# A change to a kernel

A Trainium2 kernel in Tile. Each change is traced through the code before it is run; then its result is given, and at the end why.

## The inputs

From the reference program:

~~~python
kernel_name = 'mk_recurrent_d4_jaxref_r8_f5cb34'
~~~

The reference program's inputs, by name, type and shape:

~~~text
L0_attn_X: float32 [2, 1024, 128]
L0_attn_Wq: float32 [2048, 128]
L0_attn_Wk: float32 [2048, 128]
L0_attn_Wv: float32 [2048, 128]
L0_attn_Wo: float32 [128, 2048]
L0_attn_lambda_q1: float32 [8, 128]
L0_attn_lambda_k1: float32 [8, 128]
L0_attn_lambda_q2: float32 [8, 128]
L0_attn_lambda_k2: float32 [8, 128]
L0_attn_rms_scale: float32 [256]
L0_ffn_w1_w: float32 [512, 128]
L0_ffn_w1_s: float32 [512]
L0_ffn_w2_w: float32 [512, 128]
L0_ffn_w2_s: float32 [512]
L0_ffn_h1_w: float32 [512, 512]
L0_ffn_h1_s: float32 [512]
L0_ffn_h2_w: float32 [512, 512]
L0_ffn_h2_s: float32 [512]
L0_ffn_w3_w: float32 [128, 512]
L0_ffn_w3_s: float32 [128]
L1_attn_W_qkv: float32 [384, 128]
L1_attn_W_o: float32 [128, 128]
L1_ffn_gate_w: float32 [8, 128]
L1_ffn_expert_w1: float32 [8, 128, 256]
L1_ffn_expert_w2: float32 [8, 256, 128]
L1_ffn_ln_gamma: float32 [128]
L1_ffn_ln_beta: float32 [128]
L2_attn_attn_circuit_params: float32 [16, 8]
L2_attn_ffn_circuit_params: float32 [16]
L2_attn_w1: float32 [512, 16]
L2_attn_b1: float32 [512]
L2_attn_w2: float32 [128, 512]
L2_attn_b2: float32 [128]
L2_attn_gamma1: float32 [128]
L2_attn_beta1: float32 [128]
L2_attn_gamma2: float32 [128]
L2_attn_beta2: float32 [128]
L2_ffn_gate_w: float32 [16, 128]
L2_ffn_Wg: float32 [16, 512, 128]
L2_ffn_Wu: float32 [16, 512, 128]
L2_ffn_Wd: float32 [16, 128, 512]
L2_ffn_Sg: float32 [256, 128]
L2_ffn_Su: float32 [256, 128]
L2_ffn_Sd: float32 [128, 256]
L3_attn_W1: float32 [128, 384]
L3_attn_b1: float32 [384]
L3_attn_W2: float32 [128, 128]
L3_attn_b2: float32 [128]
L3_ffn_kernel: float32 [128, 128]
L3_ffn_bias: float32 [128]
L3_ffn_a: float32 [128, 16]
L3_ffn_b: float32 [16, 128]
~~~

## The kernel

This version passes the check below. Parts that the changes do not touch are left out, as marked.

~~~python
import math
from contextlib import ExitStack
import numpy as np
import concourse.bass as bass
from concourse import mybir
from concourse.masks import make_identity
from concourse._compat import with_exitstack
F32 = mybir.dt.float32
BF16 = mybir.dt.bfloat16
I32 = mybir.dt.int32
AF = mybir.ActivationFunctionType
ALU = mybir.AluOpType
AX = mybir.AxisListType
PSUM = bass.MemoryType.PSUM
P = 128
B, S, D = 2, 1024, 128
NT = B * S // P
NG = NT // 4
EPS = 1e-5
H0, DH0, FF0 = 8, 128, 512
LAMBDA_INIT = 0.8 - 0.6 * math.exp(-0.3 * 1)
H1, DK, WIN = 16, 8, 64
E1, FF1 = 8, 256
KW = 192
NQ, FF2 = 16, 512
E2, I2, IS2 = 16, 512, 256
CAP = int(B * S * 2.0 / E2)
NEG_BIG = 1e10
QMAX = 7.0
RANK = 16
PV = {}
for _n, _w in (("rms", 2), ("w1_s", 4), ("w2_s", 4), ("h1_s", 4), ("h2_s", 4), ("b1", 4), ("bq", 4), ("bk", 4)):
    PV[_n] = (sum(w for _, w in PV.values()), _w)
BV = ("w3_s", "ln_g", "ln_b", "g1", "be1", "b2", "g2", "be2", "bv", "b2o")
WM = {}
for _n, _w in (
    ("qk1", 1024), ("v1", 128), ("o1", 128), ("gate1", E1),
    ("w2_2", 512), ("gate2", E2), ("sh", 768),
    ("qk3", 1024), ("v3", 128), ("o3", 128), ("kern", 128), ("lora_a", RANK),
):
    WM[_n] = (sum(w for _, w in WM.values()), _w)
NPV = sum(w for _, w in PV.values())
NWM = sum(w for _, w in WM.values())
class Ctx:
    pass
def copy_on(nc, which, out, in_):
    if which:
        nc.scalar.copy(out, in_)
    else:
        nc.vector.tensor_copy(out, in_)
def rsqrt(k, pool, out, in_, n):
    k.nc.gpsimd.tensor_tensor(out, in_, k.neg_half[:, :n], ALU.pow)
def normalise(k, pool, src, dst, gamma=None, beta=None, tag="ln"):
    nc = k.nc
    st = pool.tile([P, 4, 6], F32, tag=tag + "st", name="st")
    mv = pool.tile([P, 4, 2], F32, tag=tag + "mv", name="mv")
    ve = pool.tile([P, 4], F32, tag=tag + "ve", name="ve")
    rs = pool.tile([P, 4], F32, tag=tag + "rs", name="rs")
# ... lines 59 to 70 left out
def layernorm_in(k, li):
    nc, tc = k.nc, k.tc
    with (
        tc.tile_pool(name=f"ln{li}", bufs=3) as pool,
        tc.tile_pool(name=f"lnp{li}", bufs=4, space=PSUM) as pp,
    ):
        for g in range(NG):
            sl = slice(4 * g, 4 * g + 4)
            normalise(k, pool, k.x[:, sl, :], k.xn[:, sl, :])
            pt = pp.tile([P, 4, P], F32, tag="pt", name=f"pt{li}_{g}")
# ... lines 81 to 83 left out
def gate_residual(k, pool, t0, n, g, out=None):
    nc = k.nc
    sl = slice(t0, t0 + n)
    nc.gpsimd.tensor_tensor(g, g, k.s[:, sl, :], ALU.mult)
    nc.gpsimd.tensor_tensor(k.x[:, sl, :], k.x[:, sl, :], g, ALU.add)
    if out is not None:
        nc.sync.dma_start(out[:, sl, :], k.x[:, sl, :])
def l0_attention(k):
    nc, tc = k.nc, k.tc
    scaling = 1.0 / math.sqrt(DH0)
    with ExitStack() as ctx:
        wp = ctx.enter_context(tc.tile_pool(name="a0w", bufs=2))
        qkv = ctx.enter_context(tc.tile_pool(name="a0qkv", bufs=2))
        ep = ctx.enter_context(tc.tile_pool(name="a0e", bufs=2))
        tp = ctx.enter_context(tc.tile_pool(name="a0t", bufs=2))
        up = ctx.enter_context(tc.tile_pool(name="a0u", bufs=1))
        sp = ctx.enter_context(tc.tile_pool(name="a0s", bufs=4))
        p_sc = ctx.enter_context(tc.tile_pool(name="a0psc", bufs=2, space=PSUM))
        p_tr = ctx.enter_context(tc.tile_pool(name="a0ptr", bufs=2, space=PSUM))
        p_mm = ctx.enter_context(tc.tile_pool(name="a0pmm", bufs=2, space=PSUM))
        prod = sp.tile([P, 2, H0], F32, tag="prod", name="prod", bufs=1)
        nc.vector.tensor_tensor(prod, k.lam_in[:, 0::2, :], k.lam_in[:, 1::2, :], ALU.mult)
        pl = p_mm.tile([P, 512], F32, tag="mm", name="pl")
# ... lines 107 to 109 left out
        lam = sp.tile([P, 2, H0], F32, tag="lam", name="lam", bufs=1)
        nc.scalar.activation(lam.rearrange("p a h -> p (a h)"), pl[:, : 2 * H0], AF.Exp)
        neglam = sp.tile([P, H0], F32, tag="neglam", name="neglam", bufs=1)
        nc.vector.tensor_tensor(neglam, lam[:, 1, :], lam[:, 0, :], ALU.subtract)
        nc.vector.tensor_scalar(neglam, neglam, -LAMBDA_INIT, None, ALU.add)
        rms = sp.tile([P, 2], F32, tag="rms", name="rms", bufs=1)
        nc.vector.tensor_scalar(rms, k.pv("rms"), 1.0 - LAMBDA_INIT, None, ALU.mult)
        for h in range(H0):
            w = wp.tile([P, 3, 256], F32, tag="w", name=f"w0_{h}")
            nc.sync.dma_start(w, k.i["l0_qkv"][h].rearrange("p (a e) -> p a e", a=3))
            wo = wp.tile([P, 2, D], F32, tag="wo", name=f"wo0_{h}")
            nc.sync.dma_start(wo, k.i["l0_o"][h].rearrange("p (c d) -> p c d", c=2))
            for b in range(B):
                u = f"{h}_{b}"
                qT = qkv.tile([P, 2, S], F32, tag="qT", name=f"qT{u}")
                kT = qkv.tile([P, 2, S], F32, tag="kT", name=f"kT{u}")
                v = qkv.tile([P, 8, 256], F32, tag="v", name=f"v{u}")
                for m in range(2):
                    for n in range(2):
                        src = k.xnT[:, b * S + n * 512 : b * S + (n + 1) * 512]
                        pq = p_mm.tile([P, 512], F32, tag="mm", name=f"pq{u}_{m}{n}")
                        nc.tensor.matmul(pq, lhsT=w[:, 0, m * P : (m + 1) * P], rhs=src, start=True, stop=True)
                        nc.scalar.activation(qT[:, m, n * 512 : (n + 1) * 512], pq, AF.Copy, scale=scaling)
                        pk = p_mm.tile([P, 512], F32, tag="mm", name=f"pk{u}_{m}{n}")
                        nc.tensor.matmul(pk, lhsT=w[:, 1, m * P : (m + 1) * P], rhs=src, start=True, stop=True)
                        nc.vector.tensor_copy(kT[:, m, n * 512 : (n + 1) * 512], pk)
                for t in range(4):
                    pv = p_mm.tile([P, 2, 256], F32, tag="mm", name=f"pv{u}_{t}")
# ... lines 138 to 143 left out
                for hf in range(2):
                    uh = f"{u}_{hf}"
                    aT = tp.tile([P, 8, 512], F32, tag="aT", name=f"aT{uh}")
                    s1 = sp.tile([P, 4], F32, tag="s1", name=f"s1{uh}")
                    s2 = sp.tile([P, 4], F32, tag="s2", name=f"s2{uh}")
                    for qi in range(4):
                        q0 = hf * 512 + qi * P
                        e = []
                        for m in range(2):
                            ps = p_sc.tile([P, S], F32, tag="sc", name=f"sc{uh}_{qi}{m}")
# ... lines 154 to 161 left out
                            nm = sp.tile([P, 1], F32, tag=f"nm{m}", name=f"nm{uh}_{qi}{m}")
                            nc.vector.tensor_reduce(nm, ps, AX.X, ALU.max, negate=True)
                            em = ep.tile([P, S], F32, tag=f"e{m}", name=f"e{uh}_{qi}{m}")
# ... lines 165 to 167 left out
                        c = sp.tile([P, 1], F32, tag="c", name=f"c{uh}_{qi}")
# ... lines 169 to 173 left out
                        for a in range(2):
                            pt = p_tr.tile([P, 4, P], F32, tag="tr", name=f"tr{uh}_{qi}{a}")
# ... lines 176 to 179 left out
                    uT = up.tile([P, 2, 512], F32, tag="uT", name=f"uT{uh}")
                    sq = up.tile([P, 2, 512], F32, tag="sq", name=f"sq{uh}")
                    for d in range(2):
                        pu = p_mm.tile([P, 512], F32, tag="mm", name=f"pu{uh}_{d}")
# ... lines 184 to 189 left out
                    pm = p_mm.tile([P, 512], F32, tag="mm", name=f"pm{uh}")
                    po = p_mm.tile([P, 4, D], F32, tag="mm", name=f"po{uh}")
# ... lines 192 to 208 left out
                    fa = sp.tile([P, 4], F32, tag="fa", name=f"fa{uh}")
                    nc.vector.scalar_tensor_tensor(fa, s1, EPS, s1, ALU.mult, ALU.mult)
                    fv = sp.tile([P, 4], F32, tag="fv", name=f"fv{uh}")
                    nc.vector.scalar_tensor_tensor(fv, pm[:, 0:4], 1.0 / (2 * DH0), fa, ALU.mult, ALU.add)
                    f = sp.tile([P, 4], F32, tag="f", name=f"f{uh}")
# ... lines 214 to 222 left out
def l0_ffn(k, wf):
    nc, tc = k.nc, k.tc
    w12, hw, w3 = wf
    with (
        tc.tile_pool(name="f0", bufs=2) as pool,
        tc.tile_pool(name="f0t", bufs=3) as tmp,
        tc.tile_pool(name="f0p", bufs=8, space=PSUM) as pp,
    ):
        cur = pool.tile([P, 4, B * S], F32, tag="h", name="h0")
        for g in range(NG):
            cols = slice(g * 512, (g + 1) * 512)
            for j in range(4):
                pa = pp.tile([P, 512], F32, tag="mm", name=f"f0a{g}_{j}")
                nc.tensor.matmul(pa, lhsT=w12[:, 0, j * P : (j + 1) * P], rhs=k.xnT[:, cols], start=True, stop=True)
                pb = pp.tile([P, 512], F32, tag="mm", name=f"f0b{g}_{j}")
                nc.tensor.matmul(pb, lhsT=w12[:, 1, j * P : (j + 1) * P], rhs=k.xnT[:, cols], start=True, stop=True)
                a = tmp.tile([P, 512], F32, tag="a", name=f"f0s{g}_{j}")
                nc.scalar.activation(a, pa, AF.Silu, scale=k.pv("w1_s", j))
                nc.vector.scalar_tensor_tensor(cur[:, j, cols], pb, k.pv("w2_s", j), a, ALU.mult, ALU.mult)
        for l, sc in enumerate(("h1_s", "h2_s")):
            nxt = pool.tile([P, 4, B * S], F32, tag="h", name=f"h{l + 1}")
            for g in range(NG):
                cols = slice(g * 512, (g + 1) * 512)
                for j in range(4):
                    ph = pp.tile([P, 512], F32, tag="mm", name=f"f0h{l}_{g}_{j}")
# ... lines 248 to 253 left out
        for g in range(NG):
            po = pp.tile([P, 4, D], F32, tag="mm", name=f"f0o{g}")
# ... lines 256 to 261 left out
            y = tmp.tile([P, 4, D], F32, tag="y", name=f"f0y{g}")
# ... lines 263 to 265 left out
def l1_attention(k):
# ... lines 267 to 269 left out
    with ExitStack() as ctx:
        big = ctx.enter_context(tc.tile_pool(name="a1b", bufs=1))
        wk = ctx.enter_context(tc.tile_pool(name="a1w", bufs=2))
        ep = ctx.enter_context(tc.tile_pool(name="a1e", bufs=3))
        sp = ctx.enter_context(tc.tile_pool(name="a1s", bufs=4))
        p_sc = ctx.enter_context(tc.tile_pool(name="a1psc", bufs=2, space=PSUM))
        p_tr = ctx.enter_context(tc.tile_pool(name="a1ptr", bufs=2, space=PSUM))
        p_o = ctx.enter_context(tc.tile_pool(name="a1po", bufs=1, space=PSUM))
        p_m = ctx.enter_context(tc.tile_pool(name="a1pm", bufs=1, space=PSUM))
        masks = []
        for o in (0, half, 2 * half):
            m = big.tile([P, 2, KW], F32, tag=f"m{o}", name=f"mask{o}")
# ... lines 282 to 294 left out
        qT = big.tile([P, 4, B * S], F32, tag="qT", name="q1T")
        kT = big.tile([P, 4, B * S], F32, tag="kT", name="k1T")
        w = k.wm("qk1").rearrange("p (a g c) -> p a g c", a=2, g=4)
        for n in range(NG):
            cols = slice(n * 512, (n + 1) * 512)
            for g in range(4):
                pq = p_sc.tile([P, 2, 512], F32, tag="sc", name=f"q1p{n}_{g}")
# ... lines 302 to 305 left out
        for t in range(NT):
# ... lines 307 to 311 left out
            pv = p_m.tile([P, 2, D], F32, tag="m", name=f"v1p{t}")
            nc.tensor.matmul(pv[:, 0, :], lhsT=k.xnT[:, kc : kc + P], rhs=k.wm("v1"), start=True, stop=True)
            v = wk.tile([P, 3, D], F32, tag="v", name=f"v1_{t}")
# ... lines 315 to 322 left out
            po = p_o.tile([P, D], F32, tag="o", name=f"o1p{t}")
            ssum = sp.tile([P, H1], F32, tag="ss", name=f"ss{t}")
            for u in range(4):
                gg, ip = divmod(u, 2)
                ps = p_sc.tile([P, 4, 256], F32, tag="sc", name=f"sc1_{t}_{u}")
# ... lines 328 to 342 left out
                e = ep.tile([P, 2, 2, KW], F32, tag="e", name=f"e1_{t}_{u}")
# ... lines 344 to 351 left out
                nm = sp.tile([P, 4], F32, tag="nm", name=f"nm1_{t}_{u}")
# ... lines 353 to 363 left out
                pa = p_tr.tile([P, 4, P], F32, tag="tr", name=f"ta{t}_{u}")
# ... lines 365 to 367 left out
                pb = p_tr.tile([P, 2, P], F32, tag="tr", name=f"tb{t}_{u}")
                for ii in range(2):
                    nc.tensor.transpose(pb[:, ii, :], ep2[:, ii, P : 2 * P], k.ident)
                ea = ep.tile([P, 4, P], F32, tag="ea", name=f"ea{t}_{u}")
                nc.scalar.copy(ea, pa)
                eb = ep.tile([P, 2, P], F32, tag="eb", name=f"eb{t}_{u}")
# ... lines 374 to 380 left out
            rs = sp.tile([P, H1], F32, tag="rs", name=f"rs{t}")
            nc.vector.reciprocal(rs, ssum)
            o = wk.tile([P, H1, DK], F32, tag="o", name=f"o1_{t}")
# ... lines 384 to 387 left out
def attention_out(k, pool, pp, o, w, t, bias):
    nc = k.nc
    pt = pp.tile([P, P], F32, tag="m", name=f"aot{t}")
    nc.tensor.transpose(pt, o.rearrange("p h d -> p (h d)"), k.ident)
    oT = pool.tile([P, P], F32, tag="oT", name=f"aoT{t}")
    nc.scalar.copy(oT, pt)
    py = pp.tile([P, D], F32, tag="m", name=f"aoy{t}")
    nc.tensor.matmul(py, lhsT=oT, rhs=w, start=True, stop=True)
    if bias is None:
        nc.vector.tensor_copy(k.s[:, t, :], py)
    else:
        nc.vector.tensor_tensor(k.s[:, t, :], py, bias, ALU.add)
def softmax_parts(k, pool, pl, n):
    nc = k.nc
    mx = pool.tile([P, NT], F32, tag="gmx", name="gmx")
    nc.vector.tensor_reduce(mx, pl, AX.X, ALU.max)
    d = pool.tile([P, NT, n], F32, tag="gd", name="gd")
    nc.vector.tensor_tensor(d, pl, mx[:, :, None].to_broadcast([P, NT, n]), ALU.subtract)
    e = pool.tile([P, NT, n], F32, tag="ge", name="ge")
    nc.scalar.activation(e, d, AF.Exp)
    r = pool.tile([P, NT], F32, tag="gr", name="gr")
    nc.vector.tensor_reduce(r, e, AX.X, ALU.add)
    nc.vector.reciprocal(r, r)
    return d, e, r
def gate_logits(k, pp, w, n):
    nc = k.nc
    pl = pp.tile([P, NT, n], F32, tag="mm", name="gl")
    for t in range(NT):
        nc.tensor.matmul(pl[:, t, :], lhsT=k.xnT[:, t * P : (t + 1) * P], rhs=w, start=True, stop=True)
    return pl
def l1_ffn(k, w1, w2):
    nc, tc = k.nc, k.tc
    with (
        tc.tile_pool(name="f1g", bufs=1) as gp,
        tc.tile_pool(name="f1h", bufs=2) as hp,
        tc.tile_pool(name="f1t", bufs=3) as tmp,
        tc.tile_pool(name="f1p", bufs=8, space=PSUM) as pp,
    ):
        pl = gate_logits(k, pp, k.wm("gate1"), E1)
        d, e, r = softmax_parts(k, gp, pl, E1)
        rev = gp.tile([P, E1], F32, tag="rev", name="rev")
# ... lines 429 to 431 left out
        cand = gp.tile([P, NT, E1], F32, tag="cand", name="cand")
        nc.vector.tensor_scalar(cand, d, 0.0, None, ALU.is_ge)
        nc.vector.tensor_tensor(cand, cand, rev[:, None, :].to_broadcast([P, NT, E1]), ALU.mult)
        first = gp.tile([P, NT], F32, tag="first", name="first")
        nc.vector.tensor_reduce(first, cand, AX.X, ALU.max)
        wt = gp.tile([P, NT, E1], F32, tag="wt", name="wt")
        nc.vector.tensor_tensor(wt, cand, first[:, :, None].to_broadcast([P, NT, E1]), ALU.is_equal)
        tv = gp.tile([P, NT], F32, tag="tv", name="tv")
# ... lines 440 to 443 left out
        acc = gp.tile([P, NT, D], F32, tag="acc", name="acc1")
        for ex in range(E1):
            h = hp.tile([P, 2, B * S], F32, tag="h", name=f"h1_{ex}")
            for n in range(NG):
                cols = slice(n * 512, (n + 1) * 512)
                for c in range(2):
                    ph = pp.tile([P, 512], F32, tag="mm", name=f"f1h{ex}_{n}_{c}")
# ... lines 451 to 454 left out
            for n in range(NG):
                py = pp.tile([P, 4, D], F32, tag="mm", name=f"f1y{ex}_{n}")
# ... lines 457 to 468 left out
        for n in range(NG):
            y = tmp.tile([P, 4, D], F32, tag="y", name=f"f1z{n}")
# ... lines 471 to 473 left out
def accumulate(k, acc, py, w, first):
    if first:
        k.nc.vector.tensor_scalar(acc, py, w, None, ALU.mult)
    else:
        k.nc.vector.scalar_tensor_tensor(acc, py, w, acc, ALU.mult, ALU.add)
def cosine(k, pool, out, in_, n, tag):
    nc = k.nc
    big = 1.5 * 2.0**23
    hi = float(np.float32(6.28125))
    lo = 2.0 * math.pi - hi
    kk = pool.tile([P, n], F32, tag=tag, name="kk")
    nc.vector.tensor_scalar(kk, in_, 1.0 / (2.0 * math.pi), 0.25, ALU.mult, ALU.add)
    nc.vector.tensor_scalar(kk, kk, big, big, ALU.add, ALU.subtract)
    nc.vector.scalar_tensor_tensor(out, kk, -hi, in_, ALU.mult, ALU.add)
    nc.vector.scalar_tensor_tensor(out, kk, -lo, out, ALU.mult, ALU.add)
    nc.vector.tensor_scalar(out, out, -4.712388, 1.5707961, ALU.max, ALU.min)
    nc.scalar.activation(out, out, AF.Sin, bias=k.half_pi)
def l2_attention(k):
    nc, tc = k.nc, k.tc
    with (
        tc.tile_pool(name="a2", bufs=1) as pool,
        tc.tile_pool(name="a2t", bufs=2) as tmp,
        tc.tile_pool(name="a2p", bufs=3, space=PSUM) as pp,
        tc.tile_pool(name="a2q", bufs=2, space=PSUM) as pq,
    ):
        x1 = pool.tile([P, NT, D], F32, tag="x1", name="x1")
        q = pool.tile([P, NT, NQ], F32, tag="q", name="q2")
        qT = pool.tile([NQ, B * S], F32, tag="qT", name="q2T")
        h = pool.tile([P, 4, B * S], F32, tag="h", name="h2")
        for n in range(NG):
            sl = slice(4 * n, 4 * n + 4)
            c = tmp.tile([P, 4, D], F32, tag="c", name=f"c2_{n}")
# ... lines 506 to 513 left out
        qi = pool.tile([P, NT, NQ], F32, tag="qi", name="q2i")
# ... lines 515 to 520 left out
        for n in range(NG):
            pt = pq.tile([NQ, 4, P], F32, tag="t", name=f"q2t{n}")
# ... lines 523 to 525 left out
        for n in range(NG):
            cols = slice(n * 512, (n + 1) * 512)
            for j in range(4):
                ph = pp.tile([P, 512], F32, tag="mm", name=f"h2p{n}_{j}")
# ... lines 530 to 532 left out
        for n in range(NG):
            sl = slice(4 * n, 4 * n + 4)
            py = pp.tile([P, 4, D], F32, tag="mm", name=f"y2p{n}")
# ... lines 536 to 541 left out
            y = tmp.tile([P, 4, D], F32, tag="y", name=f"y2_{n}")
# ... lines 543 to 545 left out
def choose_tokens(k, pool, pp, p):
    nc = k.nc
    thr = pool.tile([P, E2], I32, tag="thr", name="thr")
    nc.vector.memset(thr, 0)
    def flat(a):
        return a.rearrange("p t e -> p (t e)")
    def count(mask, name):
        pc = pp.tile([P, NT, E2], F32, tag="sel", name=f"pc{name}")
        nc.tensor.matmul(flat(pc), lhsT=k.ones_h, rhs=flat(mask), start=True, stop=True)
        c = pool.tile([P, E2], F32, tag="cnt", name=f"cnt{name}", bufs=2)
        nc.vector.tensor_reduce(c, pc.rearrange("p t e -> p e t"), AX.X, ALU.add)
        return pc, c
    for bit in range(29, -1, -1):
        cand = pool.tile([P, E2], I32, tag="cnd", name=f"cnd{bit}", bufs=2)
        nc.vector.tensor_scalar(cand, thr, 1 << bit, None, ALU.bitwise_or)
        mask = pool.tile([P, NT, E2], BF16, tag="msk", name=f"msk{bit}", bufs=2)
# ... lines 562 to 564 left out
        _, c = count(mask, str(bit))
        inc = pool.tile([P, E2], I32, tag="inc", name=f"inc{bit}", bufs=2)
# ... lines 567 to 569 left out
    gt = pool.tile([P, NT, E2], BF16, tag="gt", name="gt")
    nc.vector.tensor_tensor(gt, p, tb, ALU.is_gt)
    eq = pool.tile([P, NT, E2], BF16, tag="eq", name="eq")
    nc.vector.tensor_tensor(eq, p, tb, ALU.is_equal)
    _, ngt = count(gt, "gt")
    need = pool.tile([P, E2], F32, tag="need", name="need")
    nc.vector.tensor_scalar(need, ngt, -1.0, float(CAP), ALU.mult, ALU.add)
    tot, _ = count(eq, "eq")
    before = pool.tile([P, NT, E2], F32, tag="bef", name="before")
# ... lines 579 to 581 left out
    pb = pp.tile([P, NT, E2], F32, tag="sel", name="pbef")
# ... lines 583 to 587 left out
    wt = pool.tile([P, NT, E2], F32, tag="wt", name="wt2")
    nc.vector.tensor_tensor(wt, before, p, ALU.mult)
    return wt
def l2_ffn(k):
    nc, tc = k.nc, k.tc
    with (
        tc.tile_pool(name="f2g", bufs=1) as gp,
        tc.tile_pool(name="f2w", bufs=3) as wp,
        tc.tile_pool(name="f2h", bufs=2) as hp,
        tc.tile_pool(name="f2t", bufs=3) as tmp,
        tc.tile_pool(name="f2p", bufs=4, space=PSUM) as pp,
        tc.tile_pool(name="f2y", bufs=2, space=PSUM) as py_,
        tc.tile_pool(name="f2s", bufs=2, space=PSUM) as ps_,
    ):
        pl = gate_logits(k, pp, k.wm("gate2"), E2)
        _, e, r = softmax_parts(k, gp, pl, E2)
        nc.vector.tensor_tensor(e, e, r[:, :, None].to_broadcast([P, NT, E2]), ALU.mult)
        wt = choose_tokens(k, gp, ps_, e)
        acc = gp.tile([P, NT, D], F32, tag="acc", name="acc2")
        for ex in range(-1, E2):
# ... lines 608 to 610 left out
            else:
                w = wp.tile([P, 3 * I2], F32, tag="w", name=f"w2_{ex}")
                nc.sync.dma_start(w, k.i["l2_e"][ex])
            w = w.rearrange("p (a c d) -> p a c d", a=3, d=P)
            h = hp.tile([P, 4, B * S], F32, tag="h", name=f"h2_{ex}")
            for n in range(NG):
                cols = slice(n * 512, (n + 1) * 512)
                for j in range(nj):
                    pg = pp.tile([P, 512], F32, tag="mm", name=f"f2g{ex}_{n}_{j}")
                    nc.tensor.matmul(pg, lhsT=w[:, 0, j, :], rhs=k.xnT[:, cols], start=True, stop=True)
                    pu = pp.tile([P, 512], F32, tag="mm", name=f"f2u{ex}_{n}_{j}")
                    nc.tensor.matmul(pu, lhsT=w[:, 1, j, :], rhs=k.xnT[:, cols], start=True, stop=True)
                    a = tmp.tile([P, 512], F32, tag="a", name=f"f2a{ex}_{n}_{j}")
                    nc.scalar.activation(a, pg, AF.Gelu)
                    nc.vector.tensor_tensor(h[:, j, cols], pu, a, ALU.mult)
            for n in range(NG):
                py = py_.tile([P, 4, D], F32, tag="y", name=f"f2y{ex}_{n}")
# ... lines 628 to 642 left out
        for n in range(NG):
            y = tmp.tile([P, 4, D], F32, tag="y", name=f"f2z{n}")
            nc.scalar.activation(y, acc[:, 4 * n : 4 * n + 4, :], AF.Silu)
            gate_residual(k, tmp, 4 * n, 4, y)
def l3_attention(k):
    nc, tc = k.nc, k.tc
    scale = 1.0 / math.sqrt(DK)
    with ExitStack() as ctx:
        big = ctx.enter_context(tc.tile_pool(name="a3b", bufs=1))
        wk = ctx.enter_context(tc.tile_pool(name="a3w", bufs=2))
        ep = ctx.enter_context(tc.tile_pool(name="a3e", bufs=3))
        sp = ctx.enter_context(tc.tile_pool(name="a3s", bufs=4))
        p_sc = ctx.enter_context(tc.tile_pool(name="a3psc", bufs=2, space=PSUM))
        p_tr = ctx.enter_context(tc.tile_pool(name="a3ptr", bufs=2, space=PSUM))
        p_o = ctx.enter_context(tc.tile_pool(name="a3po", bufs=1, space=PSUM))
        p_m = ctx.enter_context(tc.tile_pool(name="a3pm", bufs=1, space=PSUM))
        causal = big.tile([P, P], F32, tag="causal", name="causal")
        nc.gpsimd.memset(causal, 0.0)
        nc.gpsimd.affine_select(
            out=causal, in_=causal, compare_op=ALU.is_ge, fill=-NEG_BIG, base=0, pattern=[[-1, P]], channel_multiplier=1
        )
        qT = big.tile([P, 4, B * S], F32, tag="qT", name="q3T")
        kT = big.tile([P, 4, B * S], F32, tag="kT", name="k3T")
        v = big.tile([P, NT, D], F32, tag="v", name="v3")
        w = k.wm("qk3").rearrange("p (a g c) -> p a g c", a=2, g=4)
        bq = sp.tile([P, 4], F32, tag="bq", name="bq", bufs=1)
        nc.vector.tensor_scalar(bq, k.pv("bq"), scale, None, ALU.mult)
        for n in range(NG):
            cols = slice(n * 512, (n + 1) * 512)
            for g in range(4):
                pq = p_sc.tile([P, 2, 512], F32, tag="sc", name=f"q3p{n}_{g}")
# ... lines 674 to 676 left out
                nc.vector.tensor_scalar(kT[:, g, cols], pq[:, 1, :], k.pv("bk", g), None, ALU.add)
            pv = p_tr.tile([P, 4, D], F32, tag="tr", name=f"v3p{n}")
# ... lines 679 to 683 left out
            nc.vector.tensor_tensor(
                v[:, 4 * n : 4 * n + 4, :], pv, k.bv("bv")[:, None, :].to_broadcast([P, 4, D]), ALU.add
            )
        for t in range(NT):
            b, qt = divmod(t, S // P)
            L = (qt + 1) * P
            ns = 2 if L <= 512 else 1
            qc = slice(t * P, (t + 1) * P)
            po = p_o.tile([P, D], F32, tag="o", name=f"o3p{t}")
            ssum = sp.tile([P, H1], F32, tag="ss", name=f"ss3_{t}")
            for h0 in range(0, H1, ns):
                ps = p_sc.tile([P, ns, 1024 // ns], F32, tag="sc", name=f"sc3_{t}_{h0}")
                for j in range(ns):
                    g, i = divmod(h0 + j, 4)
                    for c0 in range(0, L, 512):
                        c1 = min(c0 + 512, L)
                        nc.tensor.matmul(
                            ps[:, j, c0:c1],
                            lhsT=qT[32 * i : 32 * i + DK, g, qc],
                            rhs=kT[32 * i : 32 * i + DK, g, b * S + c0 : b * S + c1],
                            start=True,
                            stop=True,
                        )
                nc.vector.tensor_tensor(
                    ps[:, :, L - P : L], ps[:, :, L - P : L], causal[:, None, :].to_broadcast([P, ns, P]), ALU.add
                )
                nm = sp.tile([P, ns], F32, tag="nm", name=f"nm3_{t}_{h0}")
                nc.vector.tensor_reduce(nm, ps[:, :, 0:L], AX.X, ALU.max, negate=True)
                e = ep.tile([P, ns, L], F32, tag="e", name=f"e3_{t}_{h0}")
                for j in range(ns):
                    nc.scalar.activation(
                        e[:, j, :],
                        ps[:, j, 0:L],
                        AF.Exp,
                        bias=nm[:, j : j + 1],
                        accum_out=ssum[:, h0 + j : h0 + j + 1],
                    )
                eT = ep.tile([P, ns * (qt + 1), P], F32, tag="eT", name=f"eT3_{t}_{h0}")
                ef = e.rearrange("p s (a c) -> p (s a) c", c=P)
                nblk = ns * (qt + 1)
                for a0 in range(0, nblk, 4):
                    na = min(4, nblk - a0)
                    pt = p_tr.tile([P, na, P], F32, tag="tr", name=f"tr3_{t}_{h0}_{a0}")
                    for a in range(na):
                        nc.tensor.transpose(pt[:, a, :], ef[:, a0 + a, :], k.ident)
                    copy_on(nc, (a0 // 4 + h0 // ns) % 2, eT[:, a0 : a0 + na, :], pt)
                for j in range(ns):
                    hc = slice((h0 + j) * DK, (h0 + j + 1) * DK)
                    for a in range(qt + 1):
                        nc.tensor.matmul(
                            po[:, hc],
                            lhsT=eT[:, j * (qt + 1) + a, :],
                            rhs=v[:, b * 8 + a, hc],
                            start=(a == 0),
                            stop=(a == qt),
                        )
            rs = sp.tile([P, H1], F32, tag="rs", name=f"rs3_{t}")
            nc.vector.reciprocal(rs, ssum)
            o = wk.tile([P, H1, DK], F32, tag="o", name=f"o3_{t}")
            nc.vector.tensor_tensor(
                o, po.rearrange("p (h d) -> p h d", h=H1), rs[:, :, None].to_broadcast([P, H1, DK]), ALU.mult
            )
            attention_out(k, wk, p_m, o, k.wm("o3"), t, k.bv("b2o"))
def l3_ffn(k, out):
    nc, tc = k.nc, k.tc
    big = 1.5 * 2.0**23
    with (
        tc.tile_pool(name="f3", bufs=1) as pool,
        tc.tile_pool(name="f3t", bufs=4) as tmp,
        tc.tile_pool(name="f3p", bufs=6, space=PSUM) as pp,
    ):
        w = k.wm("kern")
        am = pool.tile([P, 1], F32, tag="am", name="am")
        nc.vector.tensor_reduce(am, w, AX.X, ALU.max, apply_absolute_value=True)
        pa = pp.tile([P, 512], F32, tag="mm", name="amT")
        nc.tensor.transpose(pa[0:1, 0:P], am, k.ident)
        a1 = pool.tile([1, 1], F32, tag="a1", name="a1")
        nc.vector.tensor_reduce(a1, pa[0:1, 0:P], AX.X, ALU.max)
        pb = pp.tile([P, 512], F32, tag="mm", name="amB")
        nc.tensor.matmul(pb[:, 0:1], lhsT=k.ones[0:1, :], rhs=a1, start=True, stop=True)
        sc = pool.tile([P, 1], F32, tag="sc", name="qsc")
        nc.vector.tensor_scalar(sc, pb[:, 0:1], 1.0 / QMAX, None, ALU.mult)
        rsc = pool.tile([P, 1], F32, tag="rsc", name="qrsc")
        nc.vector.reciprocal(rsc, sc)
        wq = pool.tile([P, D], F32, tag="wq", name="wq")
        nc.vector.tensor_scalar(wq, w, rsc, big, ALU.mult, ALU.add)
        nc.vector.tensor_scalar(wq, wq, big, -8.0, ALU.subtract, ALU.max)
        nc.vector.tensor_scalar(wq, wq, 7.0, sc, ALU.min, ALU.mult)
        zT = pool.tile([RANK + 1, B * S], F32, tag="zT", name="zT")
        nc.gpsimd.memset(zT, 1.0)
        for n in range(NG):
            cols = slice(n * 512, (n + 1) * 512)
            pz = pp.tile([P, 512], F32, tag="mm", name=f"pz{n}")
            nc.tensor.matmul(pz[0:RANK, :], lhsT=k.wm("lora_a"), rhs=k.xnT[:, cols], start=True, stop=True)
            nc.vector.tensor_copy(zT[0:RANK, cols], pz[0:RANK, :])
        for n in range(NG):
            py = pp.tile([P, 4, D], F32, tag="mm", name=f"f3y{n}")
            for i in range(4):
                tok = slice((4 * n + i) * P, (4 * n + i + 1) * P)
                nc.tensor.matmul(py[:, i, :], lhsT=k.xnT[:, tok], rhs=wq, start=True, stop=False)
                nc.tensor.matmul(py[:, i, :], lhsT=zT[:, tok], rhs=k.lora_b, start=False, stop=True)
            y = tmp.tile([P, 4, D], F32, tag="y", name=f"f3z{n}")
            nc.scalar.activation(y, py, AF.Silu)
            gate_residual(k, tmp, 4 * n, 4, y, out)
@with_exitstack
def recurrent_kernel(ctx: ExitStack, tc, ins, out, layers=(0, 1, 2, 3)):
# ... lines 790 to 792 left out
    cp = ctx.enter_context(tc.tile_pool(name="const", bufs=1))
    ap = ctx.enter_context(tc.tile_pool(name="acts", bufs=1))
    k.x = ap.tile([P, NT, D], F32, tag="x", name="x")
    k.xn = ap.tile([P, NT, D], F32, tag="xn", name="xn")
    k.xnT = ap.tile([P, B * S], F32, tag="xnT", name="xnT")
    k.s = ap.tile([P, NT, D], F32, tag="s", name="s")
# ... lines 799 to 801 left out
    k.ident = cp.tile([P, P], F32, tag="ident", name="ident")
    make_identity(nc, k.ident)
    k.ones = cp.tile([P, P], F32, tag="ones", name="ones")
    nc.vector.memset(k.ones, 1.0)
    k.neg_half = cp.tile([P, 4], F32, tag="neg_half", name="neg_half")
    nc.vector.memset(k.neg_half, -0.5)
    k.half_pi = cp.tile([P, 1], F32, tag="half_pi", name="half_pi")
    nc.vector.memset(k.half_pi, math.pi / 2)
    k.ones_h = cp.tile([P, P], BF16, tag="ones_h", name="ones_h")
    nc.vector.memset(k.ones_h, 1.0)
    k.tri_h = cp.tile([P, P], BF16, tag="tri_h", name="tri_h")
# ... lines 813 to 815 left out
    pv = cp.tile([P, NPV], F32, tag="pv", name="pv")
    nc.scalar.dma_start(pv, ins["pv"])
    k.lam_in = cp.tile([P, 4, H0], F32, tag="lam_in", name="lam_in")
    nc.scalar.dma_start(k.lam_in, ins["lam"].rearrange("p (a h) -> p a h", a=4))
    bv = cp.tile([P, len(BV), D], F32, tag="bv", name="bv")
    nc.gpsimd.dma_start(bv.rearrange("p a d -> p (a d)"), ins["bv"].partition_broadcast(P))
    wm = cp.tile([P, NWM], F32, tag="wm", name="wm")
    nc.gpsimd.dma_start(wm, ins["wm"])
    k.w1_2 = cp.tile([NQ, FF2], F32, tag="w1_2", name="w1_2")
    nc.gpsimd.dma_start(k.w1_2, ins["l2_w1"])
    k.lora_b = cp.tile([RANK + 1, D], F32, tag="lora_b", name="lora_b")
    nc.gpsimd.dma_start(k.lora_b, ins["l3_b"])
    def pv_of(name, j=None):
        at, n = PV[name]
        return pv[:, at : at + n] if j is None else pv[:, at + j : at + j + 1]
    def wm_of(name):
        at, n = WM[name]
        return wm[:, at : at + n]
    k.pv, k.wm = pv_of, wm_of
    k.bv = lambda name: bv[:, BV.index(name), :]
    o = out.rearrange("b (t p) d -> p (b t) d", p=P)
    for li in layers:
        layernorm_in(k, li)
        if li == 0:
            with tc.tile_pool(name="w0f", bufs=1, side="right") as wp:
                w12 = wp.tile([P, 2, FF0], F32, tag="w12", name="w12")
                nc.gpsimd.dma_start(w12, ins["l0_w12"].rearrange("p (a f) -> p a f", a=2))
                hw = wp.tile([P, 2, 4, FF0], F32, tag="hw", name="hw")
                nc.gpsimd.dma_start(hw, ins["l0_h"].rearrange("p (l c f) -> p l c f", l=2, c=4))
                w3 = wp.tile([P, 4, D], F32, tag="w3", name="w3")
# ... lines 846 to 848 left out
        elif li == 1:
            with tc.tile_pool(name="w1f", bufs=1, side="right") as wp:
                w1 = wp.tile([P, E1, FF1], F32, tag="w1", name="ew1")
                nc.gpsimd.dma_start(w1, ins["l1_w1"].rearrange("e d f -> d e f"))
                w2 = wp.tile([P, E1, 2, D], F32, tag="w2", name="ew2")
# ... lines 854 to 865 left out
def padded_heads(w):
    out = np.zeros((w.shape[0], 4, 4, 32), w.dtype)
    out[..., :DK] = w.reshape(w.shape[0], 4, 4, DK)
    return out.reshape(w.shape[0], 512)
def chunked(w):
    n = w.shape[1]
    return w.reshape(-1, P, n).transpose(1, 0, 2).reshape(P, -1)
def packed(a):
# ... lines 874 to 893 left out
    def expert(g, u, d):
        return np.concatenate([g.T, u.T, chunked(d.T)], axis=1)
# ... lines 896 to 901 left out
    m["o3"] = a["L3_attn_W2"]
# ... lines 903 to 905 left out
    def columns(v):
        return v.reshape(-1, P).T
# ... lines 908 to 914 left out
    rows = {
        "w3_s": a["L0_ffn_w3_s"],
        "ln_g": a["L1_ffn_ln_gamma"],
        "ln_b": a["L1_ffn_ln_beta"],
        "g1": a["L2_attn_gamma1"],
        "be1": a["L2_attn_beta1"],
# ... lines 921 to 930 left out
def kernel(**inputs):
# ... lines 932 to 936 left out
    for name, a in packed(inputs).items():
        arrays[f"in_{name}"] = a
        ins[name] = nc.dram_tensor(f"in_{name}", a.shape, mybir.dt.from_np(a.dtype), kind="ExternalInput").ap()
    out = nc.dram_tensor("out", (B, S, D), F32, kind="ExternalOutput").ap()
# ... lines 941 to 945 left out
~~~

## The check

Each version is built for the chip and then run in the instruction-level simulator with its race detector on. The run must end, and the outputs must be finite and agree with the reference within bounds. A version can fail by a data race, a semaphore race, a deadlock, NaN or inf, wrong values, a read of memory that it has not written, or a refusal by the build. The simulator fills memory that was never written with NaN and refuses most reads of bytes that still belong to an earlier tile. Tile gives a tile its slot at its first write; tiles of one tag take their slots in the order in which the code first writes them, while other ready work may be reordered; a deadlock over slots is found when the kernel is built.

## Change 1, to the kernel above

~~~diff
--- before.py
+++ after.py
@@ -36,7 +36,7 @@
 for _n, _w in (
     ("qk1", 1024), ("v1", 128), ("o1", 128), ("gate1", E1),
     ("w2_2", 512), ("gate2", E2), ("sh", 768),
-    ("qk3", 1024), ("v3", 128), ("o3", 128), ("kern", 128), ("lora_a", RANK),
+    ("qk3", 1024), ("v3", 128), ("o3", 512), ("kern", 128), ("lora_a", RANK),
 ):
     WM[_n] = (sum(w for _, w in WM.values()), _w)
 NPV = sum(w for _, w in PV.values())
@@ -644,106 +644,202 @@
             y = tmp.tile([P, 4, D], F32, tag="y", name=f"f2z{n}")
             nc.scalar.activation(y, acc[:, 4 * n : 4 * n + 4, :], AF.Silu)
             gate_residual(k, tmp, 4 * n, 4, y)
+def head_rows(k, pool):
+    nc = k.nc
+    ind = pool.tile([P, 1], F32, tag="ind", name="ind")
+    nc.vector.tensor_reduce(ind, k.ident[:, DK::32], AX.X, ALU.add)
+    sel = pool.tile([P, P], F32, tag="sel", name="sel")
+    nc.vector.tensor_copy(
+        sel.rearrange("p (i c) -> p i c", i=4), k.ident[:, DK::32][:, :, None].to_broadcast([P, 4, 32])
+    )
+    return ind, sel
 def l3_attention(k):
     nc, tc = k.nc, k.tc
     scale = 1.0 / math.sqrt(DK)
     with ExitStack() as ctx:
         big = ctx.enter_context(tc.tile_pool(name="a3b", bufs=1))
         wk = ctx.enter_context(tc.tile_pool(name="a3w", bufs=2))
-        ep = ctx.enter_context(tc.tile_pool(name="a3e", bufs=3))
+        on_ = ctx.enter_context(tc.tile_pool(name="a3n", bufs=1))
+        ep = ctx.enter_context(tc.tile_pool(name="a3e", bufs=4))
         sp = ctx.enter_context(tc.tile_pool(name="a3s", bufs=4))
-        p_sc = ctx.enter_context(tc.tile_pool(name="a3psc", bufs=2, space=PSUM))
-        p_tr = ctx.enter_context(tc.tile_pool(name="a3ptr", bufs=2, space=PSUM))
+        p_s = ctx.enter_context(tc.tile_pool(name="a3ps", bufs=2, space=PSUM))
+        p_t = ctx.enter_context(tc.tile_pool(name="a3pt", bufs=2, space=PSUM))
         p_o = ctx.enter_context(tc.tile_pool(name="a3po", bufs=1, space=PSUM))
         p_m = ctx.enter_context(tc.tile_pool(name="a3pm", bufs=1, space=PSUM))
-        causal = big.tile([P, P], F32, tag="causal", name="causal")
-        nc.gpsimd.memset(causal, 0.0)
-        nc.gpsimd.affine_select(
-            out=causal, in_=causal, compare_op=ALU.is_ge, fill=-NEG_BIG, base=0, pattern=[[-1, P]], channel_multiplier=1
-        )
+        zero = big.tile([P, P], F32, tag="zero", name="zero")
+        nc.gpsimd.memset(zero, 0.0)
+        masks = []
+        for name, step, mul in (("cqk", -1, 1), ("ckq", 1, -1)):
+            m = big.tile([P, P], BF16, tag=name, name=name)
+            nc.gpsimd.affine_select(
+                out=m, in_=zero, compare_op=ALU.is_ge, fill=-NEG_BIG, base=0, pattern=[[step, P]], channel_multiplier=mul
+            )
+            masks.append(m)
+        mqk, mkq = masks
+        ident_h = big.tile([P, P], BF16, tag="ident_h", name="ident_h")
+        nc.vector.tensor_copy(ident_h, k.ident)
+        ind, sel = head_rows(k, big)
         qT = big.tile([P, 4, B * S], F32, tag="qT", name="q3T")
         kT = big.tile([P, 4, B * S], F32, tag="kT", name="k3T")
-        v = big.tile([P, NT, D], F32, tag="v", name="v3")
+        v = big.tile([P, NT, H1, 32], F32, tag="v", name="v3")
+        nc.gpsimd.memset(v, 0.0)
+        nc.gpsimd.memset(v[:, :, :, DK : DK + 1], 1.0)
+        nms = []
+        for j in range(2):
+            nm = big.tile([P, 4, 4, 4, 32], F32, tag=f"nm{j}", name=f"nm3_{j}")
+            nc.gpsimd.memset(nm, 0.0)
+            nms.append(nm)
         w = k.wm("qk3").rearrange("p (a g c) -> p a g c", a=2, g=4)
         bq = sp.tile([P, 4], F32, tag="bq", name="bq", bufs=1)
         nc.vector.tensor_scalar(bq, k.pv("bq"), scale, None, ALU.mult)
+        bk = sp.tile([P, 4], F32, tag="bk", name="bk", bufs=1)
+        nc.vector.tensor_scalar(bk, k.pv("bk"), ind, None, ALU.add)
         for n in range(NG):
             cols = slice(n * 512, (n + 1) * 512)
             for g in range(4):
-                pq = p_sc.tile([P, 2, 512], F32, tag="sc", name=f"q3p{n}_{g}")
+                pq = p_t.tile([P, 2, 512], F32, tag="st", name=f"q3p{n}_{g}")
                 nc.tensor.matmul(pq[:, 0, :], lhsT=w[:, 0, g, :], rhs=k.xnT[:, cols], start=True, stop=True)
                 nc.tensor.matmul(pq[:, 1, :], lhsT=w[:, 1, g, :], rhs=k.xnT[:, cols], start=True, stop=True)
                 nc.scalar.activation(qT[:, g, cols], pq[:, 0, :], AF.Identity, scale=scale, bias=bq[:, g : g + 1])
-                nc.vector.tensor_scalar(kT[:, g, cols], pq[:, 1, :], k.pv("bk", g), None, ALU.add)
-            pv = p_tr.tile([P, 4, D], F32, tag="tr", name=f"v3p{n}")
+                nc.vector.tensor_scalar(kT[:, g, cols], pq[:, 1, :], bk[:, g : g + 1], None, ALU.add)
+            pv = p_s.tile([P, 4, D], F32, tag="s", name=f"v3p{n}")
             for i in range(4):
                 t = 4 * n + i
                 nc.tensor.matmul(
                     pv[:, i, :], lhsT=k.xnT[:, t * P : (t + 1) * P], rhs=k.wm("v3"), start=True, stop=True
                 )
             nc.vector.tensor_tensor(
-                v[:, 4 * n : 4 * n + 4, :], pv, k.bv("bv")[:, None, :].to_broadcast([P, 4, D]), ALU.add
+                v[:, 4 * n : 4 * n + 4, :, 0:DK],
+                pv.rearrange("p t (h d) -> p t h d", h=H1),
+                k.bv("bv").rearrange("p (h d) -> p h d", h=H1)[:, None, :, :].to_broadcast([P, 4, H1, DK]),
+                ALU.add,
             )
-        for t in range(NT):
-            b, qt = divmod(t, S // P)
-            L = (qt + 1) * P
-            ns = 2 if L <= 512 else 1
-            qc = slice(t * P, (t + 1) * P)
-            po = p_o.tile([P, D], F32, tag="o", name=f"o3p{t}")
-            ssum = sp.tile([P, H1], F32, tag="ss", name=f"ss3_{t}")
-            for h0 in range(0, H1, ns):
-                ps = p_sc.tile([P, ns, 1024 // ns], F32, tag="sc", name=f"sc3_{t}_{h0}")
-                for j in range(ns):
-                    g, i = divmod(h0 + j, 4)
-                    for c0 in range(0, L, 512):
-                        c1 = min(c0 + 512, L)
+        def maxima(b, c, tt, nm):
+            u = f"{b}{c}{tt}"
+            q0 = b * S + (4 * c + tt) * P
+            r0 = b * S + 512 * c
+            r = (tt + 1) * P
+            hb = 512 // r if r < 512 else 1
+            if c:
+                nf = sp.tile([P, 4, 4], F32, tag="nf", name=f"nf{u}")
+                nr = sp.tile([P, 4, 4], F32, tag="nr", name=f"nr{u}")
+                for g in range(4):
+                    for i in range(4):
+                        rows = slice(32 * i, 32 * i + DK)
+                        ps = p_s.tile([P, 512], F32, tag="s", name=f"sf{u}{g}{i}")
                         nc.tensor.matmul(
-                            ps[:, j, c0:c1],
-                            lhsT=qT[32 * i : 32 * i + DK, g, qc],
-                            rhs=kT[32 * i : 32 * i + DK, g, b * S + c0 : b * S + c1],
-                            start=True,
+                            ps, lhsT=qT[rows, g, q0 : q0 + P], rhs=kT[rows, g, b * S : b * S + 512], start=True, stop=True
+                        )
+                        nc.vector.tensor_reduce(nf[:, g, i : i + 1], ps, AX.X, ALU.max, negate=True)
+            for g0 in range(0, 4, hb):
+                for i0 in range(0, 4, 2):
+                    pss = [p_s.tile([P, hb, r], F32, tag="s", name=f"sr{u}{g0}{i0 + a}") for a in range(2)]
+                    for ps in pss:
+                        for j in range(hb):
+                            nc.tensor.matmul(
+                                ps[:, j, r - P : r],
+                                lhsT=ident_h,
+                                rhs=mqk,
+                                start=(j == 0),
+                                stop=False,
+                                skip_group_check=True,
+                            )
+                    for j in range(hb):
+                        for a, ps in enumerate(pss):
+                            rows = slice(32 * (i0 + a), 32 * (i0 + a) + DK)
+                            nc.tensor.matmul(
+                                ps[:, j, :],
+                                lhsT=qT[rows, g0 + j, q0 : q0 + P],
+                                rhs=kT[rows, g0 + j, r0 : r0 + r],
+                                start=False,
+                                stop=(j == hb - 1),
+                                skip_group_check=True,
+                            )
+                    for a, ps in enumerate(pss):
+                        out = nr[:, g0 : g0 + hb, i0 + a] if c else nm[:, tt, g0 : g0 + hb, i0 + a, DK]
+                        nc.vector.tensor_reduce(out, ps, AX.X, ALU.max, negate=True)
+            if c:
+                nc.vector.tensor_tensor(nm[:, tt, :, :, DK], nf, nr, ALU.min)
+        def maxima_rows(b, c, g, nm):
+            pt = p_m.tile([P, 512], F32, tag="m", name=f"nmT{b}{c}{g}")
+            for tt in range(4):
+                nc.tensor.transpose(
+                    pt[:, tt * P : (tt + 1) * P], nm[:, tt, g, :, :].rearrange("p i c -> p (i c)"), k.ident
+                )
+            dst = qT[:, g, b * S + 512 * c : b * S + 512 * (c + 1)]
+            nc.vector.tensor_tensor(dst, dst, pt, ALU.add)
+        def attend(b, c, g, oT):
+            u = f"{b}{c}{g}"
+            po = p_o.tile([P, 512], F32, tag="o", name=f"o3p{u}")
+            q0 = b * S + 512 * c
+            nk = 4 * (c + 1)
+            for kt in range(nk):
+                n0 = max(0, kt * P - 512 * c)
+                diag = kt >= 4 * c
+                for pr in range(2):
+                    ps = p_t.tile([P, 2, 512], F32, tag="st", name=f"st{u}{kt}{pr}")
+                    if diag:
+                        for j in range(2):
+                            nc.tensor.matmul(
+                                ps[:, j, n0 : n0 + P], lhsT=ident_h, rhs=mkq, start=True, stop=False, skip_group_check=True
+                            )
+                    for j in range(2):
+                        rows = slice(32 * (2 * pr + j), 32 * (2 * pr + j) + DK + 1)
+                        nc.tensor.matmul(
+                            ps[:, j, n0:512],
+                            lhsT=kT[rows, g, b * S + kt * P : b * S + (kt + 1) * P],
+                            rhs=qT[rows, g, q0 + n0 : q0 + 512],
+                            start=not diag,
                             stop=True,
+                            skip_group_check=True,
                         )
-                nc.vector.tensor_tensor(
-                    ps[:, :, L - P : L], ps[:, :, L - P : L], causal[:, None, :].to_broadcast([P, ns, P]), ALU.add
-                )
-                nm = sp.tile([P, ns], F32, tag="nm", name=f"nm3_{t}_{h0}")
-                nc.vector.tensor_reduce(nm, ps[:, :, 0:L], AX.X, ALU.max, negate=True)
-                e = ep.tile([P, ns, L], F32, tag="e", name=f"e3_{t}_{h0}")
-                for j in range(ns):
-                    nc.scalar.activation(
-                        e[:, j, :],
-                        ps[:, j, 0:L],
-                        AF.Exp,
-                        bias=nm[:, j : j + 1],
-                        accum_out=ssum[:, h0 + j : h0 + j + 1],
+                    e = ep.tile([P, 2, 512], F32, tag="e", name=f"e3{u}{kt}{pr}")
+                    nc.scalar.activation(e[:, :, n0:512], ps[:, :, n0:512], AF.Exp)
+                    for j in range(2):
+                        i = 2 * pr + j
+                        nc.tensor.matmul(
+                            po[32 * i : 32 * i + 32, n0:512],
+                            lhsT=v[:, b * 8 + kt, 4 * g + i, :],
+                            rhs=e[:, j, n0:512],
+                            start=(kt == 0),
+                            stop=(kt == nk - 1),
+                            skip_group_check=True,
+                        )
+            ou = wk.tile([P, 512], F32, tag="ou", name=f"ou{u}")
+            nc.scalar.copy(ou, po)
+            pr_ = p_m.tile([P, 512], F32, tag="m", name=f"su{u}")
+            nc.tensor.matmul(pr_, lhsT=sel, rhs=ou, start=True, stop=True)
+            rec = wk.tile([P, 512], F32, tag="rec", name=f"rec{u}")
+            nc.vector.reciprocal(rec, pr_)
+            nc.gpsimd.tensor_tensor(oT[:, g, :], ou, rec, ALU.mult)
+        def project(b, c, oT):
+            wo = k.wm("o3").rearrange("p (g d) -> p g d", g=4)
+            t0 = b * 8 + 4 * c
+            py = p_m.tile([P, 4, D], F32, tag="m", name=f"y3{b}{c}")
+            for tt in range(4):
+                for g in range(4):
+                    nc.tensor.matmul(
+                        py[:, tt, :],
+                        lhsT=oT[:, g, tt * P : (tt + 1) * P],
+                        rhs=wo[:, g, :],
+                        start=(g == 0),
+                        stop=(g == 3),
                     )
-                eT = ep.tile([P, ns * (qt + 1), P], F32, tag="eT", name=f"eT3_{t}_{h0}")
-                ef = e.rearrange("p s (a c) -> p (s a) c", c=P)
-                nblk = ns * (qt + 1)
-                for a0 in range(0, nblk, 4):
-                    na = min(4, nblk - a0)
-                    pt = p_tr.tile([P, na, P], F32, tag="tr", name=f"tr3_{t}_{h0}_{a0}")
-                    for a in range(na):
-                        nc.tensor.transpose(pt[:, a, :], ef[:, a0 + a, :], k.ident)
-                    copy_on(nc, (a0 // 4 + h0 // ns) % 2, eT[:, a0 : a0 + na, :], pt)
-                for j in range(ns):
-                    hc = slice((h0 + j) * DK, (h0 + j + 1) * DK)
-                    for a in range(qt + 1):
-                        nc.tensor.matmul(
-                            po[:, hc],
-                            lhsT=eT[:, j * (qt + 1) + a, :],
-                            rhs=v[:, b * 8 + a, hc],
-                            start=(a == 0),
-                            stop=(a == qt),
-                        )
-            rs = sp.tile([P, H1], F32, tag="rs", name=f"rs3_{t}")
-            nc.vector.reciprocal(rs, ssum)
-            o = wk.tile([P, H1, DK], F32, tag="o", name=f"o3_{t}")
             nc.vector.tensor_tensor(
-                o, po.rearrange("p (h d) -> p h d", h=H1), rs[:, :, None].to_broadcast([P, H1, DK]), ALU.mult
+                k.s[:, t0 : t0 + 4, :], py, k.bv("b2o")[:, None, :].to_broadcast([P, 4, D]), ALU.add
             )
-            attention_out(k, wk, p_m, o, k.wm("o3"), t, k.bv("b2o"))
+        units = [(b, c) for b in range(B) for c in range(2)]
+        for tt in range(4):
+            maxima(*units[0], tt, nms[0])
+        for j, (b, c) in enumerate(units):
+            for g in range(4):
+                maxima_rows(b, c, g, nms[j % 2])
+            oT = on_.tile([P, 4, 512], F32, tag="oT", name=f"oT3_{b}{c}")
+            for g in range(4):
+                if j + 1 < len(units):
+                    maxima(*units[j + 1], g, nms[(j + 1) % 2])
+                attend(b, c, g, oT)
+            project(b, c, oT)
 def l3_ffn(k, out):
     nc, tc = k.nc, k.tc
     big = 1.5 * 2.0**23
@@ -899,7 +995,7 @@
     b1 = a["L3_attn_b1"].reshape(1, H1, 3, DK)
     m["qk3"] = np.concatenate([padded_heads(w1[:, :, 0]), padded_heads(w1[:, :, 1])], axis=1)
     m["v3"] = w1[:, :, 2].reshape(D, D)
-    m["o3"] = a["L3_attn_W2"]
+    m["o3"] = chunked(padded_heads(a["L3_attn_W2"].T).T)
     m["kern"] = a["L3_ffn_kernel"]
     m["lora_a"] = a["L3_ffn_a"]
     r["l3_b"] = np.concatenate([a["L3_ffn_b"], a["L3_ffn_bias"][None]], axis=0)
~~~

### Trace

1. Hunks in order.
- `WM`: `o3` widens from 128 to 512 columns, so `wm` grows by 1536 B per partition.
- `head_rows`: `ind` [P,1] and `sel` [P,P], built from `k.ident[:, DK::32]`.
- Pools: SBUF `a3n` (1) and `a3e` (4); PSUM `p_s` (2), `p_t` (2), `p_o` (1), `p_m` (1).
- New tiles: `zero`, bf16 `mqk`, `mkq`, `ident_h`; `v` [P,16,16,32]; `nm0`, `nm1`; `bk`.
- Projections: `pq` moves to `p_t`, `pv` to `p_s`.
- `maxima`, `maxima_rows`, `attend`, `project` and a unit loop replace the loop over `t`.
- `packed`: `o3` is padded per head and chunked.

2. PSUM banks. `p_s` tag `s`: [P,512], [P,4,128] and [P,hb,r] with r = 128, 256, 384, 512 and hb = 4, 2, 1, 1 all fit 2 KiB, so 2 banks. `p_t` tag `st` is 4 KiB × 2 = 4 banks. `p_o` and `p_m` take 1 each. The total is 8 of 8.

3. SBUF in layer 3, bytes per partition.
- `acts`: 4 × 8192 = 32768.
- `wm`: 1024+128+128+8+512+16+768+1024+128+512+128+16 = 4392 columns = 17568.
- Other constants: `bv` 5120, `w1_2` 2048, `ident`, `ones`, `lora_b` 1536, `ones_h`, `tri_h` 512, small tiles below 1000.
- `big`: `qT`+`kT` 65536, `v` 16·16·32·4 = 32768, `nm` 2 × 8192 = 16384, `zero`, `sel` 1024, three bf16 tiles 768.
- `wk` 2 × 2 × 2048 = 8192, `on_` 8192, `ep` 4 × 4096 = 16384, `sp` about 1000.
The sum is about 210,800. The Trainium skill, "SBUF — State Buffer", gives about 208 KiB = 212,992 usable, so the margin is roughly 2 KiB and needs a byte count. Constants: 17568 + 5120 + 2048 + 1536 + 512, plus `pv` 120, `lam_in` 128, `neg_half` 16, `half_pi` 4 = 27,052. `big`: 65536 + 32768 + 16384 + 1024 + 768 + 4 = 116,484. `sp`: 16 + 16 + 4·64·2 = 544. Total 32768 + 27052 + 116484 + 8192 + 8192 + 16384 + 544 = 209,616. With the small tiles rounded to 32 B, under 100 B more, about 3.3 KiB stays free.

4. Does the growth of `wm` break layer 0? Pools there: `acts` 32768, constants 27,052, `w0f` 4096 + 16384 + 2048 = 22,528, `a0w` 2 × (3072 + 1024) = 8192, `a0qkv` 2 × 24576 = 49152, `a0e` 2 × 2 × 4096 = 16384, `a0t` 32768, `a0u` 4096, `a0s` about 1200. About 194,000. `l2_ffn`: 59,820 + 3 × 6144 + 65536 + 3 × 4096 + `f2g` about 15,000, near 171,000. Both fit. Some lines are left out, so unseen tiles are not counted.

5. Row 8 of each head. `ident[:, 8::32]` has columns 8, 40, 72, 104, so `ind` is 1 on those partitions. `padded_heads` zeroes weight columns 8..31 of each head, so `kT` row 32i+8 becomes the padded bias plus 1. The packing of `bq` and `bk` is left out. `maxima_rows` transposes `nm[:, tt, g]`, which is zero by `memset` except at column `DK`, and adds −max to `qT` row 32i+8. The 9-row matmul in `attend` then yields q·k − max. Even a nonzero pad would be a shift per query or a scaled max, which normalisation cancels. Each `qT` column block is updated once per unit, after its `maxima` has read it.

6. Mask signs. `mqk` keeps p − j ≥ 0, query on partitions, as the old `causal` did. `mkq` keeps j − p ≥ 0, key on partitions, query ≥ key. `ident_h.T @ mask` reproduces the mask. Adding a score to −1e10 stays near −1e10 and Exp gives 0. The diagonal is unmasked, so each sum is positive.

7. Written-bits in `maxima`. The Trainium skill, "PSUM — Partial Sum Buffer", states that a first matmul clears the bits of the whole bank on its quadrants, and later ones add where set and overwrite where clear. For tt=0: j=0 starts and writes columns 0:128, j=1..3 overwrite clear columns, and the score matmuls add. For tt=1: masks land at [0,128:256] and [1,128:256]; the scores overwrite 0:128 and add on 128:256. For tt=3: mask at 384:512, score overwrites 0:384. Every column read by the reduce is written. For c=1, `ALU.min` of two negated maxima is the negated overall maximum.

8. Row tiles into one bank? In `maxima`, `a` fixes rows 32(i0+a) and owns its own `ps`; `j` varies only `g`. In `attend`, j=0 and j=1 use different rows and write `ps[:, j]`, separate 2 KiB banks of the tile. The remaining suspicion is the K=128 mask matmul followed by a row-tiled accumulate into the same bank. The skill's warning concerns different row tiles of one tiling mode; here the mask matmul occupies all rows, including those of the score matmul, and matmuls start and complete in program order. Slot reuse by other rows passes through the reader's release.

9. `attend` ranges. c=0: kt=0..3, n0 = 0, 128, 256, 384, all diagonal. c=1: kt=0..3 have n0=0 with `start=True`; kt=4..7 are diagonal with n0 = 0..384. On the diagonal the mask starts the bank at n0:n0+128, and the score adds there and overwrites the rest. Exp reads n0:512 only, and the `po` matmul reads the same range of `e`. `po[32i:32i+32]` gives each head its own quadrant, so `start=(kt == 0)` clears only that quadrant, and kt=0 covers 0:512. All 128 partitions are written before `nc.scalar.copy(ou, po)`. Output base 96 is among the legal tile positions.

10. Normalisation. `v` column 8 is 1 and columns 9..31 are 0, so `ou` row 32i+8 is the sum. `sel[p, 32i+c]` = 1 at p = 32i+8, so `pr_` broadcasts the sum over each quadrant, and `rec` is finite. GpSimd multiplies SBUF operands on matching partitions. `oT` row 32i+8 is 1, and meets a zero row: `padded_heads(W2.T).T` has row 128g+32i+d = W2[(4g+i)·8+d], zero for d ≥ 8, and `chunked` gives [p, g, d]. This matches head `4 * g + i`. In `project`, groups for tt run one after another, so a later start clears only bits of finished groups.

11. Two engines on `pq`. ScalarE reads bank 0 and VectorE bank 1, as separate banks of one tile.

12. Slot cycles. `pss` takes both `s` slots; each frees after its reduce, whose matmuls need no further slot. `p_m` runs `pt` ×4, `pr_` ×4, `py`, each freed by a VectorE reader earlier in code. `nf`, `nr` rotate over 4 slots and free at the `min`. `oT` frees after `project`, which waits only on the last `pr_` release. `nms[(j+1)%2]` is rewritten after its transposes by tracked dependency, and the zeros persist.

13. Weighing. No certain fault appears. The riskiest accesses are the mask-then-score accumulations in one bank, closed by `start=(j == 0)` with `start=False` after it and by one bank per row tile. The next risk is SBUF, 209,616 of about 212,800 bytes. A builder refusal of mixed bf16 and fp32 groups or of the bf16 `affine_select` output is possible but not shown; the Trainium skill does not say. The forecast is a pass.

Verdict before the run: it passes the check (chance of passing: 66 in 100).

### Result

The version passed the check. It also gave the right result on a Trainium2 chip.

## Why change 1 passed

A near version failed with a data race:

~~~text
PsumBankConflict: PSUM bank conflict (core 0): PE WRITE(sr00000_15143) and the earlier PE WRITE(sr00000_15143) both use PSUM bank 0, partitions 0-31, and nothing orders them: the earlier instruction is PE instruction #6652 and engine PE is only synchronized with PE instructions through #6635. PSUM collision: two Tensor Engine matmuls from different row tiles (stationary operands at SBUF partitions 0 and 32, tiling mode 32x128) write the same PSUM bank quadrant (partitions 0-127 and 0-127) without ordering. The PE array runs different row tiles of one tiling mode concurrently; on trn2 this is NRT error 1004 (PSUM_COLLISION) at 4 or more fp32 columns per matmul and silently wrong sums at 1-2 c [cut]
~~~

From that version to this one (the hunks that bear on the fault; 3 others are left out):

~~~diff
--- before.py
+++ after.py
@@ -715,48 +715,55 @@
                 ALU.add,
             )
-        def maxima(b, c, g, nm):
-            u = f"{b}{c}{g}"
-            for tt in range(4):
-                q0 = b * S + (4 * c + tt) * P
-                full = 512 * c
-                r = (tt + 1) * P
-                hb = 512 // r if r < 512 else 1
-                if c:
-                    nf = sp.tile([P, 4], F32, tag="nf", name=f"nf{u}{tt}")
-                    nr = sp.tile([P, 4], F32, tag="nr", name=f"nr{u}{tt}")
+        def maxima(b, c, tt, nm):
+            u = f"{b}{c}{tt}"
+            q0 = b * S + (4 * c + tt) * P
+            r0 = b * S + 512 * c
+            r = (tt + 1) * P
+            hb = 512 // r if r < 512 else 1
+            if c:
+                nf = sp.tile([P, 4, 4], F32, tag="nf", name=f"nf{u}")
+                nr = sp.tile([P, 4, 4], F32, tag="nr", name=f"nr{u}")
+                for g in range(4):
                     for i in range(4):
-                        ps = p_s.tile([P, 512], F32, tag="s", name=f"sf{u}{tt}{i}")
+                        rows = slice(32 * i, 32 * i + DK)
+                        ps = p_s.tile([P, 512], F32, tag="s", name=f"sf{u}{g}{i}")
                         nc.tensor.matmul(
-                            ps,
-                            lhsT=qT[32 * i : 32 * i + DK, g, q0 : q0 + P],
-                            rhs=kT[32 * i : 32 * i + DK, g, b * S : b * S + 512],
-                            start=True,
-                            stop=True,
+                            ps, lhsT=qT[rows, g, q0 : q0 + P], rhs=kT[rows, g, b * S : b * S + 512], start=True, stop=True
                         )
-                        nc.vector.tensor_reduce(nf[:, i : i + 1], ps, AX.X, ALU.max, negate=True)
-                for i0 in range(0, 4, hb):
-                    n = min(hb, 4 - i0)
-                    ps = p_s.tile([P, n, r], F32, tag="s", name=f"sr{u}{tt}{i0}")
-                    for i in range(n):
-                        nc.tensor.matmul(
-                            ps[:, i, r - P : r], lhsT=ident_h, rhs=mqk, start=(i == 0), stop=False, skip_group_check=True
-                        )
-                    for i in range(n):
-                        nc.tensor.matmul(
-                            ps[:, i, :],
-                            lhsT=qT[32 * (i0 + i) : 32 * (i0 + i) + DK, g, q0 : q0 + P],
-                            rhs=kT[32 * (i0 + i) : 32 * (i0 + i) + DK, g, b * S + full : b * S + full + r],
-                            start=False,
-                            stop=(i == n - 1),
-                            skip_group_check=True,
-                        )
-                    out = nr[:, i0 : i0 + n] if c else nm[:, tt, i0 : i0 + n, DK]
-                    nc.vector.tensor_reduce(out, ps, AX.X, ALU.max, negate=True)
-                if c:
-                    nc.vector.tensor_tensor(nm[:, tt, :, DK], nf, nr, ALU.min)
-            pt = p_m.tile([P, 512], F32, tag="m", name=f"nmT{u}")
+                        nc.vector.tensor_reduce(nf[:, g, i : i + 1], ps, AX.X, ALU.max, negate=True)
+            for g0 in range(0, 4, hb):
+                for i0 in range(0, 4, 2):
+                    pss = [p_s.tile([P, hb, r], F32, tag="s", name=f"sr{u}{g0}{i0 + a}") for a in range(2)]
+                    for ps in pss:
+                        for j in range(hb):
+                            nc.tensor.matmul(
+                                ps[:, j, r - P : r],
+                                lhsT=ident_h,
+                                rhs=mqk,
+                                start=(j == 0),
+                                stop=False,
+                                skip_group_check=True,
+                            )
+                    for j in range(hb):
+                        for a, ps in enumerate(pss):
+                            rows = slice(32 * (i0 + a), 32 * (i0 + a) + DK)
+                            nc.tensor.matmul(
+                                ps[:, j, :],
+                                lhsT=qT[rows, g0 + j, q0 : q0 + P],
+                                rhs=kT[rows, g0 + j, r0 : r0 + r],
+                                start=False,
+                                stop=(j == hb - 1),
+                                skip_group_check=True,
+                            )
+                    for a, ps in enumerate(pss):
+                        out = nr[:, g0 : g0 + hb, i0 + a] if c else nm[:, tt, g0 : g0 + hb, i0 + a, DK]
+                        nc.vector.tensor_reduce(out, ps, AX.X, ALU.max, negate=True)
+            if c:
+                nc.vector.tensor_tensor(nm[:, tt, :, :, DK], nf, nr, ALU.min)
+        def maxima_rows(b, c, g, nm):
+            pt = p_m.tile([P, 512], F32, tag="m", name=f"nmT{b}{c}{g}")
             for tt in range(4):
                 nc.tensor.transpose(
-                    pt[:, tt * P : (tt + 1) * P], nm[:, tt, :, :].rearrange("p i c -> p (i c)"), k.ident
+                    pt[:, tt * P : (tt + 1) * P], nm[:, tt, g, :, :].rearrange("p i c -> p (i c)"), k.ident
                 )
             dst = qT[:, g, b * S + 512 * c : b * S + 512 * (c + 1)]
~~~

The weakest place was the packing of several heads' scores into one PSUM bank in `maxima`. The rule is in the message and in the Trainium skill, "PSUM — Partial Sum Buffer", and the two agree: different row tiles of one tiling mode may not write one bank × quadrant at once. The result is error 1004 at 4 or more fp32 columns per matmul.

In the near version, one tile `ps = p_s.tile([P, n, r], ...)` took score matmuls with `lhsT=qT[32 * (i0 + i) : 32 * (i0 + i) + DK, ...]`. At tt=0, r=128 and n=4, so rows 0, 32, 64 and 96 each wrote 128 columns of one 2 KiB bank. The message names `sr00000` and stationary partitions 0 and 32, which fits i=0 and i=1 of the first such tile.

The passing version allocates `pss = [p_s.tile([P, hb, r], ...) for a in range(2)]` and sets `rows = slice(32 * (i0 + a), 32 * (i0 + a) + DK)`. The rows depend on `a`, which also picks the tile. The packed index `j` changes only `g0 + j`, a free-dimension offset. Each bank therefore sees one 32-row tile, and the two tiles occupy different banks.

`attend` keeps the same separation, because each `ps[:, j, ...]` of a `[P, 2, 512]` fp32 tile is a bank of its own.

The trace in hindsight. Step 8 decided it: "`a` fixes rows 32(i0+a) and owns its own `ps`" is the line the near version lacked. Step 3's total of 209,616 B recounts correctly.

False steps:
- Step 3, "under 100 B more": rounding `pv`, `neg_half`, `half_pi`, `ind`, `bq` and `bk` up to multiples of 32 B adds 8 + 16 + 28 + 28 + 16 + 16 = 112 B, so about 3 KiB stays free, and it still fits.
- Step 4, "`a0u` 4096": `uT` and `sq` take 4096 B each, so 8192 B. The total is about 198,000, not "About 194,000", and still fits.
- Step 12, `project` "waits only on the last `pr_` release": it also waits on the GpSimd writes of `oT`, which close no cycle.

Step 4 and step 5's bias padding rested on left-out lines. The pass settles step 13's doubts about mixed bf16 and fp32 groups and the bf16 `affine_select` output. The chip run gave right values with step 8's mask-then-score accumulation.

To carry over. When several small-K matmuls are packed into one PSUM tile, check which loop index moves the operands' start partition. If that index selects only a column range inside one 2 KiB bank, different row tiles of one tiling mode that write the same quadrant without ordering collide there; letting it select a separate bank, as here, avoids this.
